# A change to a kernel

A Trainium2 kernel in raw Bass. Each change is traced through the code before it is run; then its result is given, and at the end why.

## The inputs

From the reference program:

~~~python
kernel_name = 'mk_perceiver_d1_seqx_r4_973fd2'
~~~

The reference program's inputs, by name, type and shape:

~~~text
x: float32 [16, 64, 512]
ctx_1024: float32 [16, 1601, 256]
L0_xattn_Wq: float32 [512, 512]
L0_xattn_bq: float32 [512]
L0_xattn_Wk: float32 [256, 512]
L0_xattn_bk: float32 [512]
L0_xattn_Wv: float32 [256, 512]
L0_xattn_bv: float32 [512]
L0_xattn_Wkv_dca: float32 [256, 1024]
L0_xattn_bkv_dca: float32 [1024]
L0_xattn_qn_w: float32 [32]
L0_xattn_qn_b: float32 [32]
L0_xattn_kn_w: float32 [32]
L0_xattn_kn_b: float32 [32]
L0_xattn_kn_dca_w: float32 [32]
L0_xattn_kn_dca_b: float32 [32]
L0_xattn_Wo: float32 [512, 512]
L0_xattn_bo: float32 [512]
L0_attn_Wq: float32 [512, 512]
L0_attn_Wk: float32 [512, 128]
L0_attn_Wv: float32 [512, 128]
L0_attn_Wo: float32 [512, 512]
L0_ffn_w_gate_router: float32 [8, 512]
L0_ffn_w_gate_proj: float32 [8, 192, 512]
L0_ffn_w_up_proj: float32 [8, 192, 512]
L0_ffn_w_down_proj: float32 [8, 512, 192]
~~~

## The kernel

This version passes the check below. Parts that the changes do not touch are left out, as marked.

~~~python
from contextlib import ExitStack
import concourse.bass as bass
from concourse import mybir
ALU = mybir.AluOpType
ACT = mybir.ActivationFunctionType
AX_X = mybir.AxisListType.X
F32 = mybir.dt.float32
F32R = mybir.dt.float32r
U32 = mybir.dt.uint32
I32 = mybir.dt.int32
P = 128
B, SQ, D = 16, 64, 512
SK, DC, DCA = 1601, 256, 16
H, HD = 16, 32
T = B * SQ
NT = T // P
KD = D // P
KC = DC // P
SM = SK - DCA
CH = -(-SM // P)
LAST = CH - 1
LM = SM - LAST * P
DCA_ROW = 64
PAIRS = H // 2
GROUPS = H // 4
VW1 = HD + 1
VBUFS = 6
TAIL_ROWS, DCA_ROWS = (0, 64), (DCA_ROW, 0)
TAIL, PROJ, UNITS = LAST, 2 * CH - 1, 2 * CH
GROUP = [[u + CH * half for u in ((2 * n, 2 * n + 1) if n < 5 else (10, 11, 12))] for half in range(2) for n in range(6)]
GR = len(GROUP)
KV = 4
E_, F = 8, 192
GATE_UP = KD * 2 * F
WHALF = GATE_UP + D
WBLOCK = 2 * WHALF
REGION = T
TILES = 2 * T // P + E_ - 1
SLOT_ROWS = (E_ + 1) * REGION
TOK, TOK_S, GAIN, WEIGHT, FIRST, HIGH, RSTD, SHIFT, ROW = range(D, D + 9)
PICK = 2
CONSTS = P + 2 * NT + 2 * E_ + 2 * TILES + 1
SPARE = 3 * T
SCALE = HD ** -0.5
LN_EPS = 1e-5
HEAD_EPS = 1e-6
MASKED = -1e30
SAFE_SCORE = 0.001
TABLES = "natural_log_exp_and_others"
def head_view(ap):
    return ap.rearrange("p (h d) -> p h d", d=HD)
def spread(ap, n):
    return ap.unsqueeze(2).to_broadcast([ap.shape[0], ap.shape[1], n])
class Sems:
    def __init__(self, nc, ctx, phase):
        self.nc, self.ctx, self.phase, self.made = nc, ctx, phase, {}
    def __getitem__(self, name):
        if name not in self.made:
            self.made[name] = self.ctx.enter_context(self.nc.semaphore(f"{self.phase}_{name}"))
        return self.made[name]
def transposes(pe, bank, src, ident, n=KD):
    for k in range(n):
        last = pe.transpose(bank[:, k * P:(k + 1) * P], src[:, k * P:(k + 1) * P], ident)
    return last
def product(pe, bank, lhs, rhs):
    n = rhs.shape[1]
    for k in range(n):
        last = pe.matmul(bank, lhs[:, k, :], rhs[:, k, :], start=(k == 0), stop=(k == n - 1))
    return last
def split_product(pe, bank, terms, exact=()):
    todo = list(exact)
    for lhi, llo, rhi, rlo in terms:
        todo += [(lhi, rhi), (lhi, rlo), (llo, rhi)]
    for n, (lhs, rhs) in enumerate(todo):
        last = pe.matmul(bank, lhs, rhs, start=(n == 0), stop=(n == len(todo) - 1))
    return last
def rsqrt_seed(nc, act, seed, log, v, eps, done, count):
    nc.scalar.activation(log, v, ACT.Ln, bias=eps).then_inc(done, 1)
    act.wait_ge(done, count)
    return nc.scalar.activation(seed, log, ACT.Exp, scale=-0.5)
def rsqrt_refine(nc, dve, out, tmp, v, eps, seed, first, second, count):
    nc.vector.scalar_tensor_tensor(out=tmp, in0=v, scalar=eps, in1=seed, op0=ALU.add, op1=ALU.mult).then_inc(first, 1)
    dve.wait_ge(first, count)
    nc.vector.scalar_tensor_tensor(out=tmp, in0=tmp, scalar=-0.5, in1=seed, op0=ALU.mult, op1=ALU.mult).then_inc(second, 1)
    dve.wait_ge(second, count)
    return nc.vector.scalar_tensor_tensor(out=out, in0=tmp, scalar=1.5, in1=seed, op0=ALU.add, op1=ALU.mult)
EARLY = 2
def early_buffer(c):
    return c % 2
LANDING = ((0, 4), (4, 8), (8, LAST))
def load_context(sp, io, g, b, free=None):
# ... lines 92 to 98 left out
def prepare(nc, io, g, psum):
    with ExitStack() as ctx:
# ... lines 101 to 145 left out
        with nc.Block() as block:
# ... lines 147 to 171 left out
            def _(act):
                act.preload_act_table_set(TABLES)
                act.dma_start(g.ident[:], io["ident"]).then_inc(s["ident"], 16)
# ... lines 175 to 234 left out
            def _(pool):
                pool.sem_inc(s["qsq"], 2)
                def square(i, u):
                    pool.wait_ge(s["qb"], done(i, u))
                    pool.wait_ge(s["qrd"], before(i, u))
                    nc.gpsimd.tensor_tensor(sq[:, u], qc[:, u], qc[:, u], ALU.mult).then_inc(s["qsq"], 1)
# ... lines 241 to 267 left out
            def _(dve):
# ... lines 269 to 288 left out
                def normalise_x(i, u):
                    t = i * 2 + u
                    dve.wait_ge(s["trx"], before(i, u))
                    nc.vector.tensor_scalar(xn[:, u], g.x[:, t, 0:D], mv[:, t, 0:1], rs[:].unsqueeze(2)[:, t, :],
                                            ALU.subtract, ALU.mult).then_inc(s["xn"], 1)
                def center(w):
                    rows, n = w.shape[0], w.shape[1] // HD
                    sums = msum[:].rearrange("p k h -> p (k h)")[0:rows, 0:n]
                    link(nc.vector.tensor_reduce(sums, head_view(w), AX_X, ALU.add))
                    link(nc.vector.scalar_tensor_tensor(out=head_view(w), in0=spread(sums, HD), scalar=-1.0 / HD,
                                                        in1=head_view(w), op0=ALU.mult, op1=ALU.add))
# ... lines 300 to 302 left out
                def score_range():
                    dve.wait_ge(s["norms"], 16)
                    for n in range(2):
                        last = nc.vector.tensor_tensor(cross[:, n], norms[:, 2:6, :], norms[:, n:n + 1, :].to_broadcast([1, 4, HD]),
                                                       ALU.mult)
                    link(last)
                    link(nc.vector.tensor_tensor(cross, cross, cross, ALU.mult))
                    nc.vector.tensor_reduce(peak[:], cross, AX_X, ALU.max)
                    link(nc.vector.tensor_reduce(power[:], cross, AX_X, ALU.add))
                    link(nc.vector.tensor_scalar(power[:, 0, 0:4:2], peak[:, 0, 0:4:2], 1.25 * HD / 15, None, ALU.mult))
# ... lines 313 to 315 left out
                    link(nc.vector.tensor_scalar(power[:, 0, 0:1], power[:, 0, 0:1], SAFE_SCORE ** 2 / (SCALE ** 2 * HD * 15),
# ... lines 317 to 336 left out
                def scale_heads(i, u):
# ... lines 338 to 342 left out
                    nc.vector.scalar_tensor_tensor(out=head_view(qn[:, u]), in0=head_view(qc[:, u]), scalar=HD ** 0.5,
                                                   in1=spread(qr[:, u], HD), op0=ALU.mult, op1=ALU.mult).then_inc(s["qm"], 1)
# ... lines 345 to 380 left out
            def _(pe):
                for stage in ("trx", "qp", "trq"):
                    pe.sem_inc(s[stage], 2)
                pe.wait_ge(s["ident"], 16)
                def turn_x(i, u):
                    pe.wait_ge(s["xn"], done(i, u))
                    pe.wait_ge(s["xe"], before(i, u))
                    transposes(pe, psum[:, u, :], xn[:, u, :], g.ident[:]).then_inc(s["trx"], 1)
                def project(i, u, first=False):
                    pe.wait_ge(s["xe"], done(i, u))
                    pe.wait_ge(s["qb"], before(i, u))
                    for k in range(KD):
                        if first:
# ... lines 394 to 396 left out
                def turn_heads(i, u):
                    pe.wait_ge(s["qm"], done(i, u))
                    pe.wait_ge(s["qe"], before(i, u))
                    transposes(pe, psum[:, 4 + u, :], qn[:, u, :], g.ident[:]).then_inc(s["trq"], 1)
# ... lines 401 to 433 left out
def score_maxima(nc, io, g, psum):
    K_BANK, TR_BANK, S_BANK, M_BANK = 0, 1, 2, 4
    with ExitStack() as ctx:
# ... lines 437 to 466 left out
        with nc.Block() as block:
# ... lines 468 to 483 left out
            def _(pe):
                def chunk(b, c, w):
# ... lines 486 to 493 left out
                    transposes(pe, psum[:, TR_BANK, :], kn, g.ident[:]).then_inc(s["tr"], 1)
# ... lines 495 to 505 left out
                def finish(b):
# ... lines 507 to 509 left out
                    pe.transpose(psum[0:2 * PAIRS, M_BANK, 0:P], best[:].rearrange("p n q -> p (n q)"), g.ident[:])\
# ... lines 511 to 529 left out
            def _(dve):
                links = s["link"]
                def start(b):
                    nc.vector.memset(queries[:], 0.0).then_inc(s["clear"], 1)
                    dve.wait_ge(s["clear"], b + 1)
                    for i in range(4):
                        rows, at = slice(i * HD, (i + 1) * HD), slice(i * SQ, (i + 1) * SQ)
                        nc.vector.tensor_copy(queries[rows, :, at], g.q[rows, :, bass.ds(b * SQ, SQ)]).then_inc(s["q"], 1)
                    nc.vector.memset(best[:, 0], MASKED).then_inc(s["fresh"], 1)
                def chunk(b, c, w):
# ... lines 540 to 543 left out
                    nc.vector.tensor_tensor(sq[0:w], kc[0:w], kc[0:w], ALU.mult).then_inc(links, 1)
# ... lines 545 to 550 left out
                    nc.vector.scalar_tensor_tensor(out=head_view(kn[0:w]), in0=head_view(kc[0:w]), scalar=HD ** 0.5,
                                                   in1=spread(kr[0:w], HD), op0=ALU.mult, op1=ALU.mult).then_inc(s["km"], 1)
# ... lines 553 to 564 left out
                def finish(b):
                    dve.wait_ge(s["sc"], (b + 1) * (CH + 1))
                    reduce(best[:, 1], DCA).then_inc(s["second"], 1)
                    dve.wait_ge(s["second"], b + 1)
                    nc.vector.tensor_scalar(best[:], best[:], -1.0, None, ALU.mult).then_inc(s["neg"], 1)
# ... lines 570 to 572 left out
def cross_attention(nc, io, g, psum):
    K_BANK, V_BANK, TR_BANK, S_BANK, O_BANK = 0, 1, 2, 3, 7
    S_PLACES = (S_BANK, S_BANK + 2, V_BANK)
    with ExitStack() as ctx:
# ... lines 577 to 619 left out
        def batches(eng, name, first, steps):
            def run(guarded):
                first(guarded)
# ... lines 623 to 649 left out
        def normalise(b, wait, engine):
            for n, dst in enumerate((g.ctx, od)):
                engine.tensor_tensor(dst[:], o_sb[:, n, :, 0:HD], spread(rinv[:, n], HD), ALU.mult).then_inc(s["onp"], 1)
            wait.wait_ge(s["onp"], b * 2 + 2)
            engine.tensor_tensor(g.ctx[:], g.ctx[:], od[:], ALU.add).then_inc(s["on"], 1)
        with nc.Block() as block:
            @block.sync
            def _(sp):
                def second_values(i, half):
                    rows = slice(DCA_ROWS[half], DCA_ROWS[half] + DCA)
                    sp.wait_ge(s["pv"], unit(i, same_tail((TAIL, UNITS - 1)[half])))
                    sp.dma_start(g.v_last[rows, half, 1, :, 0:HD],
# ... lines 662 to 683 left out
                def blanks(e, n):
                    sp.dma_start(io["slots"][bass.ds(e * REGION, n * 2 * P), :].rearrange("(a p) c -> a p c", a=n),
# ... lines 686 to 712 left out
            def _(act):
# ... lines 714 to 730 left out
                def k_evac(i, n):
# ... lines 732 to 734 left out
                    if tail(n):
                        for half, first in enumerate(TAIL_ROWS):
                            act.wait_ge(s["sc"], unit(i, same_tail((TAIL, UNITS - 1)[half])))
                            last = nc.scalar.activation(k32[:, 2 + half, :, first:first + LM], bank[:, :, first:first + LM],
# ... lines 739 to 743 left out
                def v_evac(i, n):
# ... lines 745 to 747 left out
                    if tail(n):
                        for half in range(2):
                            rows = slice(half * 64, half * 64 + 64)
                            act.wait_ge(s["pv"], unit(i, same_tail((TAIL, UNITS - 1)[half])))
                            last = nc.scalar.copy(g.v_last[rows, half, 0, :, 0:HD], bank[rows])
# ... lines 753 to 778 left out
                def first(guarded):
# ... lines 780 to 821 left out
                batches(act, "act", first, steps)
            @block.gpsimd
            def _(pool):
# ... lines 825 to 835 left out
                def square(i, n):
# ... lines 837 to 839 left out
                    nc.gpsimd.tensor_tensor(sq[:, buf(n)], kc[:, buf(n)], kc[:, buf(n)], ALU.mult).then_inc(s["ksq"], 1)
# ... lines 841 to 847 left out
                def first(guarded):
# ... lines 849 to 865 left out
                batches(pool, "pool", first, steps)
# ... lines 867 to 869 left out
            def _(dve):
# ... lines 871 to 882 left out
                def k_norm(i, n):
# ... lines 884 to 889 left out
                    nc.vector.scalar_tensor_tensor(out=head_view(kn[:, buf(n)]), in0=head_view(kc[:, buf(n)]),
                                                   scalar=HD ** 0.5, in1=spread(kr[:, buf(n)], HD),
                                                   op0=ALU.mult, op1=ALU.mult).then_inc(s["km"], 1)
                def queries(b, i, u, guarded):
                    dve.wait_ge(s["sc"], unit(i, u))
                    for rows, cols in blocks:
                        nc.vector.tensor_copy(g.qbd[rows, :, cols], g.q[rows, :, bass.ds(b * SQ, SQ)]).then_inc(s["qb"], 1)
# ... lines 897 to 899 left out
                def second_keys(i, half):
                    first = DCA_ROWS[half]
                    dve.wait_ge(s["sc"], unit(i, same_tail((TAIL, UNITS - 1)[half])))
                    nc.vector.tensor_copy(k32[:, 2 + half, :, first:first + DCA],
# ... lines 904 to 912 left out
                def first(guarded):
# ... lines 914 to 927 left out
                def first_norm(u):
# ... lines 929 to 932 left out
                    nc.vector.tensor_scalar(kc[:, u], g.x[:, u, 0:D], g.ln["mv"][:, u, 0:1], g.ln["rs"][:, u],
                                            ALU.subtract, ALU.mult).then_inc(s["wxn"], 1)
# ... lines 935 to 952 left out
                batches(dve, "dve", first, steps)
            @block.tensor
            def _(pe):
# ... lines 956 to 971 left out
                def turn(i, n):
# ... lines 973 to 975 left out
                    transposes(pe, psum[:, TR_BANK, :], kn[:, buf(n), :], g.ident[:]).then_inc(s["tr"], 1)
                def scores(i, u, j, guarded, values_done=None, turned_done=None):
# ... lines 978 to 999 left out
                    for n in range(GROUPS):
                        for a in range(2):
                            rows = slice(a * 2 * HD, (a + 1) * 2 * HD)
                            last = pe.matmul(out[n][a], k32[rows, k_buf(u), n, :], g.qbd[rows, n, :],
# ... lines 1004 to 1022 left out
                def turn_ctx(b):
                    pe.wait_ge(s["on"], b + 1)
                    pe.wait_ge(s["ce"], b + 1)
                    transposes(pe, psum[:, TR_BANK, :], g.ctx[:].rearrange("p q d -> p (q d)"), g.ident[:],
# ... lines 1027 to 1032 left out
                def first(guarded):
# ... lines 1034 to 1080 left out
                batches(pe, "pe", first, steps)
def load_expert(sp, io, raw, e):
    return sp.dma_start(raw, io["experts"][e])
ROUNDS = NT // 2
ROUTE, LOGITS, RANKS = 7, 272, 288
class Route:
    def __init__(self, nc, stack):
        def sb(name, shape, dt=F32):
            return stack.enter_context(nc.sbuf_tensor(f"route_{name}", shape, dt, side="right"))
        R = ROUNDS
# ... lines 1091 to 1094 left out
        self.before = c[:, 0:P]
# ... lines 1096 to 1099 left out
        self.turns, self.firsts = c[:, at:at + TILES], c[:, at + TILES:at + 2 * TILES]
# ... lines 1101 to 1114 left out
        self.chosen = sb("chosen", [P, R, 2, PICK])
        self.pick = sb("pick", [P, R, PICK, 2, E_])
        self.both = sb("both", [P, R, 2, E_])
        self.count = sb("count", [P, R + 1, E_])
        self.rank = sb("rank", [P, R, 2, E_])
        self.found = sb("found", [P, PICK, 2, E_])
        self.place = sb("place", [P, R, PICK, 2])
        self.target = sb("target", [P, R, PICK, 2], U32)
# ... lines 1123 to 1127 left out
        self.tables = {name: sb(f"table_{name}", shape, dt) for name, shape, dt in (
            ("n", [P, E_], F32), ("over", [P, E_, REGION // P], F32), ("jump", [P, E_], F32), ("past", [P, TILES, E_], F32),
            ("expert", [P, TILES], F32), ("where", [P, TILES], F32), ("upper", [P, TILES], F32),
            ("lower", [P, TILES], F32), ("first", [P, TILES], I32), ("index", [P, TILES], I32))}
# ... lines 1132 to 1135 left out
def route_turn(g, pe, i, u, bank):
    transposes(pe, bank, g.x[:, i * 2 + u, 0:D], g.ident[:]).then_inc(g.route.s["tr"], 1)
# ... lines 1138 to 1161 left out
    bank = psum[:, ROUTE, RANKS:RANKS + 3 * E_]
# ... lines 1163 to 1183 left out
def route_scatter(nc, io, g, pool, i):
    r = g.route
    pool.wait_ge(r.s["place"], i + 1)
    for u in range(2):
        for n in range(PICK):
            nc.gpsimd.indirect_dma_start(
                io["slots"][:, :], bass.IndirectOffsetOnAxis(ap=r.target[:, i, n, u:u + 1], axis=0),
                g.x[:, i * 2 + u, :], None).then_inc(r.s["slots"], 16)
def route_stats(nc, g, i, u):
    nc.vector.bn_stats(g.route.st[:, i, u, :], g.x[:, i * 2 + u, 0:D]).then_inc(g.route.s["bs"], 1)
def route_norm(nc, g, dve, i):
# ... lines 1195 to 1204 left out
    nc.vector.scalar_tensor_tensor(out=g.x[:, i * 2:i * 2 + 2, SHIFT], in0=r.mv[:, i, :, 0], scalar=-1.0, in1=rstd,
                                   op0=ALU.mult, op1=ALU.mult)
def route_sums(nc, g, dve, psum):
    r = g.route
    dve.wait_ge(r.s["columns"], 1)
    nc.vector.tensor_scalar(r.sums[:], psum[:, ROUTE, LOGITS:LOGITS + E_], -1.0, None, ALU.mult).then_inc(r.s["sums"], 1)
    r.link(dve, nc.vector.tensor_copy(r.count[:, 0], r.bases))
def route_logits(nc, g, dve, psum, i):
# ... lines 1213 to 1216 left out
    for u in range(2):
        last = nc.vector.scalar_tensor_tensor(out=r.logits[:, i, u], in0=r.sums[:], scalar=r.mv[:, i, u, 0:1],
                                              in1=psum[:, ROUTE, LOGITS + u * E_:LOGITS + (u + 1) * E_],
                                              op0=ALU.mult, op1=ALU.add)
    last.then_inc(r.s["logits"], 1)
def route_top(nc, g, dve, i):
# ... lines 1223 to 1230 left out
    nc.vector.tensor_tensor(r.gap_n[:, i], r.gap[:, i], g.x[:, i * 2:i * 2 + 2, RSTD], ALU.mult).then_inc(r.s["gap"], 1)
    r.link(dve, nc.vector.tensor_copy(r.chosen[:, i], r.idx[:, i, :, 0:PICK]))
    for n in range(PICK):
# ... lines 1234 to 1236 left out
    nc.vector.tensor_tensor(r.both[:, i], r.pick[:, i, 0], r.pick[:, i, 1], ALU.add).then_inc(r.s["both"], 1)
def route_rows(nc, g, dve, i):
# ... lines 1239 to 1245 left out
    r.link(dve, nc.vector.tensor_tensor(x[:, :, WEIGHT], r.ex[:, i], r.w1[:, i], ALU.mult))
    nc.vector.tensor_tensor(x[:, :, GAIN], r.w1[:, i], x[:, :, WEIGHT], ALU.subtract)
def route_place(nc, g, dve, psum, i):
    r = g.route
    dve.wait_ge(r.s["pf"], i + 1)
    bank = psum[:, ROUTE, RANKS:RANKS + 3 * E_]
# ... lines 1252 to 1254 left out
    for n in range(PICK):
        last = nc.vector.tensor_tensor(r.found[:, n], r.pick[:, i, n], r.rank[:, i], ALU.mult)
# ... lines 1257 to 1260 left out
def route_tables(nc, g, dve):
    r, t = g.route, g.route.tables
    r.link(dve, nc.vector.tensor_tensor(t["n"][:], r.count[:, ROUNDS], r.bases, ALU.subtract))
# ... lines 1264 to 1267 left out
    r.link(dve, nc.vector.tensor_scalar(t["jump"][:], t["n"][:], -float(P), float(REGION), ALU.mult, ALU.add))
    for e in range(1, E_):
        r.link(dve, nc.vector.tensor_tensor(t["n"][:, e:e + 1], t["n"][:, e:e + 1], t["n"][:, e - 1:e], ALU.add))
    r.link(dve, nc.vector.tensor_tensor(t["past"][:], t["n"][:].unsqueeze(1).to_broadcast([P, TILES, E_]),
                                        spread(r.turns, E_), ALU.is_le))
    r.link(dve, nc.vector.tensor_reduce(t["expert"][:], t["past"][:], AX_X, ALU.add))
    r.link(dve, nc.vector.tensor_tensor(t["past"][:], t["past"][:], t["jump"][:].unsqueeze(1).to_broadcast([P, TILES, E_]), ALU.mult))
    r.link(dve, nc.vector.tensor_reduce(t["where"][:], t["past"][:], AX_X, ALU.add))
    nc.vector.tensor_tensor(t["first"][:], t["where"][:], r.firsts, ALU.add)
# ... lines 1277 to 1280 left out
def self_attention(nc, io, g, psum):
    VW = HD + 1
    OP, TR, QB, KB, SB, PB = 0, 1, 2, 3, 4, 6
    r, R = g.route, ROUNDS
    with ExitStack() as ctx:
# ... lines 1286 to 1312 left out
        with nc.Block() as block:
            @block.sync
            def _(sp):
# ... lines 1316 to 1320 left out
                sp.wait_ge(r.s["slots"], 16 * (R - 1) * 2 * PICK)
# ... lines 1322 to 1334 left out
            def _(act):
# ... lines 1336 to 1350 left out
                def qv_evac(i, u):
# ... lines 1352 to 1357 left out
                    for b in range(2):
                        rows = slice(b * SQ, (b + 1) * SQ)
                        for r in range(2):
                            last = nc.scalar.copy(vv[rows, u, b ^ r, :, b, 0:HD], bank[rows, r])
# ... lines 1362 to 1405 left out
            def _(dve):
# ... lines 1407 to 1412 left out
                for n, dst in enumerate((g.ctx, g.od)):
                    nc.vector.tensor_tensor(dst[:], g.o_sb[:, n, :, 0:HD], spread(g.rinv[:, n], HD), ALU.mult).then_inc(s["last_np"], 1)
# ... lines 1415 to 1432 left out
                def norm(i, u):
# ... lines 1434 to 1438 left out
                    nc.vector.tensor_scalar(xn[:, u], g.x[:, i * 2 + u, 0:D], mv[:, u, 0:1], rs[:, u],
                                            ALU.subtract, ALU.mult).then_inc(s["xn"], 1)
                def keys(i, u):
# ... lines 1442 to 1444 left out
                    for n in range(KV):
                        rows = slice(n * HD, (n + 1) * HD)
                        last = nc.vector.tensor_copy(kT[rows, u, :, n, :], bank[rows])
                    last.then_inc(s["ke"], 1)
                def softmax(i, u):
                    dve.wait_ge(s["sp"], done(i, u))
                    dve.wait_ge(s["ex"], before(i, u))
                    nc.vector.scalar_tensor_tensor(
                        out=sm[:, u], in0=psum[:, SB:SB + 2, :].rearrange("p a (h t) -> p (a h) t", t=SQ), scalar=SCALE,
                        in1=mask[:].unsqueeze(1).to_broadcast([P, H, SQ]), op0=ALU.mult, op1=ALU.add).then_inc(s["sm"], 1)
# ... lines 1455 to 1459 left out
                def normalise(i, u):
# ... lines 1461 to 1468 left out
                    for a in range(2):
                        bank = psum[:, PB + a, 0:8 * VW].rearrange("p (h n) -> p h n", n=VW)
                        last = nc.vector.tensor_tensor(head_view(co[:, u])[:, 8 * a:8 * a + 8, :], bank[:, :, 0:HD],
                                                       spread(ri[:, u, 8 * a:8 * a + 8], HD), ALU.mult)
# ... lines 1473 to 1523 left out
            def _(pe):
# ... lines 1525 to 1539 left out
                def turn_x(i, u):
# ... lines 1541 to 1545 left out
                    transposes(pe, psum[:, TR, :], xn[:, u, :], g.ident[:]).then_inc(s["trx"], 1)
# ... lines 1547 to 1570 left out
                def scores(i, u):
# ... lines 1572 to 1574 left out
                    for n in range(GROUPS):
                        for j in range(2):
                            rows = slice(j * SQ, (j + 1) * SQ)
                            out = psum[rows, SB + n // 2, :].rearrange("p (v b t) -> p v b t", v=KV, b=2)[:, :, n % 2, :]
                            last = pe.matmul(out, qT[:, u, n, rows], kT[:, u, j], start=True, stop=True)
                    last.then_inc(s["sp"], 1)
                def turn_probs(i, u):
                    pe.wait_ge(s["ex"], done(i, u))
                    for n in range(2):
# ... lines 1584 to 1589 left out
                        transposes(pe, psum[:, (QB, KB)[n], :],
                                   pr[:, u, 8 * n:8 * n + 8, :].rearrange("p h t -> p (h t)"), g.ident[:]).then_inc(s[f"pt{n}"], 1)
                def weighted(i, u):
# ... lines 1593 to 1598 left out
                    for p in range(PAIRS):
                        if p % 4 == 0:
                            pe.wait_ge(s[f"pe{p // 4}"], done(i, u))
                        for j in range(2):
                            rows = slice(j * SQ, (j + 1) * SQ)
                            last = pe.matmul(psum[rows, PB + p // 4, (p % 4) * 2 * VW:(p % 4 + 1) * 2 * VW], pT[:, u, p, rows],
                                             vv[:, u, j, p % 4].rearrange("p b n -> p (b n)"), start=True, stop=True)
                    last.then_inc(s["pv"], 1)
                def turn_out(i, u):
# ... lines 1608 to 1614 left out
                    transposes(pe, psum[:, TR, :], co[:, u, :], g.ident[:]).then_inc(s["trc"], 1)
# ... lines 1616 to 1626 left out
                transposes(pe, psum[:, PB, :], g.ctx[:].rearrange("p q d -> p (q d)"), g.ident[:], 2).then_inc(s["last_ct"], 1)
# ... lines 1628 to 1670 left out
def experts(nc, io, g, psum):
    TR, GU, HT, DN = 0, 2, 4, 6
    XB = 5
    with ExitStack() as ctx:
# ... lines 1675 to 1680 left out
        rows = g.flat[:, 0:XB * ROW].rearrange("p (n d) -> p n d", n=XB)
        xn = g.flat[:, XB * ROW:XB * ROW + 2 * D].rearrange("p (n d) -> p n d", n=2)
# ... lines 1683 to 1685 left out
        total_1 = sb("moe_total", [P, D])
        total = [g.flat[:, XB * ROW + 2 * D:XB * ROW + 3 * D], total_1[:]]
# ... lines 1688 to 1691 left out
        second = sb("moe_second", [P, TILES])
        weight = sb("moe_weight", [P, TILES])
        chosen = sb("moe_chosen", [P, TILES])
        at_first = sb("moe_at_first", [P, TILES], U32)
        at_second = sb("moe_at_second", [P, TILES], U32)
# ... lines 1697 to 1700 left out
        ORDER = (0, 1, 1, 0, 1, 0, 1, 0)
        AFTER = (0, 0, 0, 1, 2, 4, 5, 6)
        LOADS = {5: 5, 6: 6, 8: 7}
        last = ROUNDS - 1
        def raw_turn(e):
            return 1 + sum(ORDER[n] == ORDER[e] for n in range(2, e)) + (ORDER[e] == 0)
        def table(eng, name, j, low, top):
            return eng.value_load(t[name][0:1, j:j + 1], min_val=low, max_val=top)
        with nc.Block() as blk:
            @blk.sync
            def _(sp):
                def load(e):
                    if e == 3:
                        sp.wait_ge(s["rest_lo"], 1)
                    else:
                        sp.wait_ge(s["wlo"], e if e == 2 else e - 1)
                    load_expert(sp, io, raws[ORDER[e]], e).then_inc(s[f"raw{ORDER[e]}"], 16)
                def rows_in(j):
                    first = table(sp, "first", j, 0, SLOT_ROWS - P)
                    if j >= XB:
                        sp.wait_ge(s["total"], j - XB + 1)
                    sp.dma_start(rows[:, j % XB, :], io["slots"][bass.ds(first, P), :]).then_inc(s[f"rows{j % XB}"], 16)
                sp.wait_ge(s["wlo"], 1)
                sp.dma_start(raws[0].rearrange("p (n d) -> p n d", d=D), io["wd_rest"]).then_inc(s["raw0"], 16)
                sp.wait_ge(s["tables"], 1)
                sp.wait_ge(r.s["slots"], 16 * ROUNDS * 2 * PICK)
                for j in range(XB):
                    rows_in(j)
                for e in range(2, 5):
                    load(e)
                for j in range(XB, TILES):
                    rows_in(j)
                    if j in LOADS:
                        load(LOADS[j])
                for n in range(2):
                    sp.wait_ge(s[f"first{n}"], 16 * ((TILES + 1 - n) // 2))
                    sp.wait_ge(s[f"second{n}"], 16 * ((TILES + 1 - n) // 2))
            @blk.gpsimd
            def _(pool):
                route_scatter(nc, io, g, pool, last)
                for j in range(TILES):
                    n = j % 2
                    pool.wait_ge(s["y"], j + 1)
                    if j:
                        pool.wait_ge(s[f"first{1 - n}"], 16 * ((j + 1) // 2))
                    nc.gpsimd.indirect_dma_start(
                        io["out"][:, :], bass.IndirectOffsetOnAxis(ap=at_first[:, j:j + 1], axis=0),
                        y[:, n, :], None).then_inc(s[f"first{n}"], 16)
                    if j >= 2:
                        pool.wait_ge(s[f"second{n}"], 16 * (j // 2))
                    nc.gpsimd.tensor_tensor(total[n], y[:, n, :], rows[:, j % XB, 0:D], ALU.add).then_inc(s["total"], 1)
                    pool.wait_ge(s["total"], j + 1)
                    nc.gpsimd.indirect_dma_start(
                        io["out"][:, :], bass.IndirectOffsetOnAxis(ap=at_second[:, j:j + 1], axis=0),
                        total[n], None, compute_op=ALU.add).then_inc(s[f"second{n}"], 16)
            @blk.scalar
            def _(act):
                def high(e):
                    if e >= 2:
                        act.wait_ge(s[f"raw{ORDER[e]}"], 16 * raw_turn(e))
                    nc.scalar.copy(block(e, 0), raws[ORDER[e]]).then_inc(s["whi"], 1)
                def x_norm(j):
                    act.wait_ge(s[f"rows{j % XB}"], 16 * (j // XB + 1))
                    if j >= 2:
                        act.wait_ge(s["tr"], j - 1)
                    row = rows[:, j % XB, :]
                    nc.scalar.activation(xn[:, j % 2], row[:, 0:D], ACT.Identity, bias=row[:, SHIFT:SHIFT + 1],
                                         scale=row[:, RSTD:RSTD + 1]).then_inc(s["xn"], 1)
                def x_high(j):
                    act.wait_ge(s["tr"], j + 1)
                    if j >= 2:
                        act.wait_ge(s["gu"], j - 1)
                    nc.scalar.copy(x_hi[:, j % 2], psum[:, TR + j % 2, :].rearrange("p (k t) -> p k t", k=KD)).then_inc(s["xhi"], 1)
                def silu(j):
                    act.wait_ge(s["gu"], j + 1)
                    if j >= 2:
                        act.wait_ge(s["hid"], j - 1)
                    nc.scalar.activation(gate[:, j % 2], psum[:, GU + j % 2, 0:F], ACT.Silu).then_inc(s["gate"], 1)
                def h_high(j):
                    act.wait_ge(s["th"], j + 1)
                    if j >= 2:
                        act.wait_ge(s["dn"], j - 1)
                    nc.scalar.copy(h_hi[:, j % 2], psum[:, HT + j % 2, 0:2 * P].rearrange("p (k t) -> p k t", k=2)).then_inc(s["hhi"], 1)
                def scale(j):
                    act.wait_ge(s["dn"], j + 1)
                    act.wait_ge(s["weight"], j + 1)
                    if j >= 2:
                        act.wait_ge(s[f"first{j % 2}"], 16 * (j // 2))
                        act.wait_ge(s["total"], j - 1)
                    nc.scalar.activation(y[:, j % 2], psum[:, DN + j % 2, :], ACT.Identity, scale=weight[:, j:j + 1]).then_inc(s["y"], 1)
                route_evac(nc, g, act, last, 0, psum[:, TR, :])
                route_evac(nc, g, act, last, 1, psum[:, TR + 1, :])
                route_seed(nc, g, act, last)
                high(0)
                route_exp(nc, g, act, last)
                act.preload_act_table(ACT.Silu)
                high(1)
                act.wait_ge(s["raw0"], 16)
                nc.scalar.copy(rest[:, 0].rearrange("p n d -> p (n d)"), raws[0]).then_inc(s["rest_hi"], 1)
                x_norm(0)
                x_norm(1)
                x_high(0)
                x_high(1)
                for j in range(TILES + 1):
                    if 0 < j and j + 1 < TILES:
                        x_high(j + 1)
                    if j + 2 < TILES:
                        x_norm(j + 2)
                    if j < TILES:
                        silu(j)
                    if j:
                        scale(j - 1)
                    if j < TILES:
                        h_high(j)
                    for e in range(2, E_):
                        if AFTER[e] == j:
                            high(e)
            @blk.vector
            def _(dve):
                def x_low(j):
                    dve.wait_ge(s["xhi"], j + 1)
                    if j >= 2:
                        dve.wait_ge(s["gu"], j - 1)
                    nc.vector.tensor_tensor(x_lo[:, j % 2], psum[:, TR + j % 2, :].rearrange("p (k t) -> p k t", k=KD),
                                            x_hi[:, j % 2].bitcast(F32), ALU.subtract).then_inc(s["xlo"], 1)
                def weights(j):
                    dve.wait_ge(s[f"rows{j % XB}"], 16 * (j // XB + 1))
                    row = rows[:, j % XB, :]
                    expert = t["expert"][:, j:j + 1]
                    nc.vector.scalar_tensor_tensor(out=second[:, j:j + 1], in0=row[:, FIRST:FIRST + 1], scalar=expert,
                                                   in1=row[:, GAIN:GAIN + 1], op0=ALU.is_equal, op1=ALU.mult)
                    nc.vector.scalar_tensor_tensor(out=chosen[:, j:j + 1], in0=row[:, HIGH:HIGH + 1], scalar=expert,
                                                   in1=r.all_tokens, op0=ALU.is_equal, op1=ALU.mult).then_inc(s["chosen"], 1)
                    dve.wait_ge(s["chosen"], j + 1)
                    nc.vector.tensor_tensor(at_first[:, j:j + 1], row[:, TOK:TOK + 1], chosen[:, j:j + 1], ALU.add)
                    nc.vector.scalar_tensor_tensor(out=at_second[:, j:j + 1], in0=chosen[:, j:j + 1], scalar=-2.0,
                                                   in1=row[:, TOK_S:TOK_S + 1], op0=ALU.mult, op1=ALU.add)
                    nc.vector.tensor_tensor(weight[:, j:j + 1], second[:, j:j + 1], row[:, WEIGHT:WEIGHT + 1], ALU.add)\
                        .then_inc(s["weight"], 1)
                def hidden(j):
                    dve.wait_ge(s["gate"], j + 1)
                    if j >= 2:
                        dve.wait_ge(s["th"], j - 1)
                    up = psum[:, GU + j % 2, F:2 * F]
                    nc.vector.tensor_tensor(hid[:, j % 2, 0:P], gate[:, j % 2, 0:P], up[:, 0:P], ALU.mult)
                    for n, name in enumerate(("lower", "upper")):
                        last_op = nc.vector.scalar_tensor_tensor(
                            out=hid[:, j % 2, P + n * 64:P + (n + 1) * 64], in0=gate[:, j % 2, P:F],
                            scalar=t[name][:, j:j + 1], in1=up[:, P:F], op0=ALU.mult, op1=ALU.mult)
                    last_op.then_inc(s["hid"], 1)
                def h_low(j):
                    dve.wait_ge(s["hhi"], j + 1)
                    if j >= 2:
                        dve.wait_ge(s["dn"], j - 1)
                    nc.vector.tensor_tensor(h_lo[:, j % 2], psum[:, HT + j % 2, 0:2 * P].rearrange("p (k t) -> p k t", k=2),
                                            h_hi[:, j % 2].bitcast(F32), ALU.subtract).then_inc(s["hlo"], 1)
                def low(e):
                    dve.wait_ge(s["whi"], e + 1)
                    nc.vector.tensor_tensor(block(e, 1), raws[ORDER[e]], block(e, 0).bitcast(F32), ALU.subtract)\
                        .then_inc(s["wlo"], 1)
                route_stats(nc, g, last, 1)
                route_norm(nc, g, dve, last)
                route_logits(nc, g, dve, psum, last)
                route_top(nc, g, dve, last)
                route_rows(nc, g, dve, last)
                route_place(nc, g, dve, psum, last)
                route_tables(nc, g, dve)
                dve.sem_inc(s["tables"], 1)
                low(0)
                low(1)
                x_low(0)
                x_low(1)
                dve.wait_ge(s["rest_hi"], 1)
                nc.vector.tensor_tensor(rest[:, 1].rearrange("p n d -> p (n d)"), raws[0],
                                        rest[:, 0].rearrange("p n d -> p (n d)").bitcast(F32), ALU.subtract).then_inc(s["rest_lo"], 1)
                for j in range(TILES):
                    weights(j)
                    hidden(j)
                    if 0 < j and j + 1 < TILES:
                        x_low(j + 1)
                    h_low(j)
                    for e in range(2, E_):
                        if AFTER[e] == j:
                            low(e)
            @blk.tensor
            def _(pe):
                def turn(j):
                    pe.wait_ge(s["xn"], j + 1)
                    if j >= 2:
                        pe.wait_ge(s["xlo"], j - 1)
                    transposes(pe, psum[:, TR + j % 2, :], xn[:, j % 2, :], g.ident[:]).then_inc(s["tr"], 1)
                def gate_up(j, base, need):
                    pe.wait_ge(s["xhi"], j + 1)
                    pe.wait_ge(s["xlo"], j + 1)
                    pe.wait_ge(s["wlo"], need)
                    if j >= 2:
                        pe.wait_ge(s["hid"], j - 1)
                    terms = [(x_hi[:, j % 2, k, :], x_lo[:, j % 2, k, :], w[:, bass.ds(base + k * 2 * F, 2 * F)],
                              w[:, bass.ds(base + (WHALF + k * 2 * F), 2 * F)]) for k in range(KD)]
                    split_product(pe, psum[:, GU + j % 2, 0:2 * F], terms).then_inc(s["gu"], 1)
                def turn_hidden(j):
                    pe.wait_ge(s["hid"], j + 1)
                    if j >= 2:
                        pe.wait_ge(s["hlo"], j - 1)
                    transposes(pe, psum[:, HT + j % 2, :], hid[:, j % 2, :], g.ident[:], 2).then_inc(s["th"], 1)
                def down(j, base, at):
                    pe.wait_ge(s["hhi"], j + 1)
                    pe.wait_ge(s["hlo"], j + 1)
                    if j == 0:
                        pe.wait_ge(s["rest_hi"], 1)
                        pe.wait_ge(s["rest_lo"], 1)
                    if j >= 2:
                        pe.wait_ge(s["y"], j - 1)
                    hi, lo = (rest[:, n].rearrange("p n d -> p (n d)") for n in range(2))
                    terms = [(h_hi[:, j % 2, 0, :], h_lo[:, j % 2, 0, :], w[:, bass.ds(base + GATE_UP, D)],
                              w[:, bass.ds(base + (WHALF + GATE_UP), D)]),
                             (h_hi[:, j % 2, 1, :], h_lo[:, j % 2, 1, :], hi[:, bass.ds(at, D)], lo[:, bass.ds(at, D)])]
                    split_product(pe, psum[:, DN + j % 2, :], terms).then_inc(s["dn"], 1)
                def steer(j):
                    e = table(pe, "index", j, 0, E_ - 1)
                    return e * WBLOCK, e % (E_ // 2) * D, e + 1 if j < E_ else E_
                for u in range(2):
                    route_turn(g, pe, last, u, psum[:, TR + u, :])
                for u in range(2):
                    route_product(g, pe, psum, last, u)
                route_ranks(g, pe, psum, last)
                pe.wait_ge(s["tables"], 1)
                held = [steer(0)]
                turn(0)
                for j in range(TILES + 1):
                    if j + 1 < TILES:
                        turn(j + 1)
                        held.append(steer(j + 1))
                    if j < TILES:
                        gate_up(j, held[j][0], held[j][2])
                    if j:
                        down(j - 1, held[j - 1][0], held[j - 1][1])
                    if j < TILES:
                        turn_hidden(j)
def build(nc, io):
    with ExitStack() as ctx:
        psum = ctx.enter_context(nc.psum_tensor("psum", [P, 8, 512], F32))
        class Shared:
            pass
        g = Shared()
        g.guards = {}
        def sb(stack, name, shape, dt=F32):
            return stack.enter_context(nc.sbuf_tensor(name, shape, dt))
        g.flat = sb(ctx, "x_sb", [P, NT * ROW])
        g.x = g.flat[:].rearrange("p (t d) -> p t d", d=ROW)
        g.ident = sb(ctx, "ident_sb", [P, P])
        g.cols = sb(ctx, "cols_sb", [P, 12])
        moe = ctx.enter_context(ExitStack())
        with ExitStack() as out_ctx:
            g.bo = sb(out_ctx, "bo_sb", [P, D])
            g.ctxT = sb(out_ctx, "ctxT", [P, 2, 2, T + SQ])
            g.wo = sb(out_ctx, "xa_wo", [P, KD, D])
            g.sa_wq = sb(out_ctx, "sa_wq", [P, KD, D])
            g.sa_wk = sb(out_ctx, "sa_wk", [P, KD, P])
            g.sa_wv = sb(out_ctx, "sa_wv", [P, KD, P])
            g.mask = sb(out_ctx, "mask", [P, SQ])
            g.sa_wo = sb(out_ctx, "sa_wo", [P, KD, D])
            g.kc = sb(out_ctx, "kc", [P, 3, D])
            g.o_sb = sb(out_ctx, "o_sb", [P, 2, PAIRS, VW1])
            g.rinv = sb(out_ctx, "rinv", [P, 2, PAIRS])
            g.od = sb(out_ctx, "od", [P, PAIRS, HD])
            g.ctx = sb(out_ctx, "ctx_sb", [P, PAIRS, HD])
            g.ln = {name: sb(out_ctx, f"sa_{name}", [P, 2, n]) for name, n in (("st", 6), ("mv", 2), ("rs", 1), ("rlog", 1), ("rseed", 1), ("rtmp", 1))}
            g.landed = [out_ctx.enter_context(nc.semaphore(f"context_{n}")) for n in range(len(LANDING) + 1)]
            with ExitStack() as xa:
                g.guard = sb(xa, "guard", [1, 1], I32)
# ... lines 1972 to 1993 left out
def kernel(**inputs):
# ... lines 1995 to 2000 left out
    kv_w = np.concatenate([a["L0_xattn_Wk"], a["L0_xattn_Wv"]], 1).reshape(DC, H, 2, HD)
    kv_b = np.concatenate([a["L0_xattn_bk"], a["L0_xattn_bv"]]).reshape(H, 2, HD)
    dca_w = a["L0_xattn_Wkv_dca"].reshape(DC, 2, D)
    dca_b = a["L0_xattn_bkv_dca"].reshape(2, D)
    def by_pair(v):
        return v.reshape((G2, 4, 2, HD) + v.shape[1:]).swapaxes(1, 2).reshape((KD, P) + v.shape[1:])
    rows = np.arange(P)
    tail_rows = [((rows >= first) & (rows < first + LM)).astype(f32) for first in TAIL_ROWS]
    dca_rows = [((rows >= first) & (rows < first + DCA)).astype(f32) for first in DCA_ROWS]
    cols = np.stack([np.tile(a[f"L0_xattn_{n}"], 4) for n in ("qn_w", "qn_b", "kn_w", "kn_b", "kn_dca_w", "kn_dca_b")]
                    + [tail_rows[0], dca_rows[0], np.full(P, HD * HEAD_EPS, f32), np.full(P, LN_EPS, f32),
                       tail_rows[1], dca_rows[1]], 1)
    context = a["ctx_1024"]
    tails = np.zeros((B // 2, DC, P), f32)
    for half, first in enumerate(TAIL_ROWS):
        tails[:, :, first:first + LM] = context[half::2, LAST * P:SM].transpose(0, 2, 1)
    wd = a["L0_ffn_w_down_proj"].transpose(0, 2, 1)
    gate_up = np.concatenate([a["L0_ffn_w_gate_proj"], a["L0_ffn_w_up_proj"]], 1).transpose(0, 2, 1)
    gate_up = gate_up.reshape(E_, KD, P, 2 * F).swapaxes(1, 2).reshape(E_, P, GATE_UP)
    tokens = np.arange(NT)[None] * P + rows[:, None]
    arrays = {
        "x": a["x"].reshape(T, D),
        "y": context[:, :SM].transpose(0, 2, 1),
        "y_tail": tails,
        "yd": context[:, SM:].transpose(2, 0, 1).reshape(DC, B * DCA),
        "wq": a["L0_xattn_Wq"], "bq": a["L0_xattn_bq"],
        "wk": kv_w[:, :, 0].reshape(DC, D), "wv": kv_w[:, :, 1].reshape(DC, D), "bk": kv_b[:, 0].reshape(D),
        "wkd": dca_w[:, 0], "wvd": dca_w[:, 1], "bkd": dca_b[0],
        "bv": np.concatenate([by_pair(kv_b[:, 1].reshape(D)), by_pair(dca_b[1])], 0).T,
        "wo": by_pair(a["L0_xattn_Wo"]), "bo": a["L0_xattn_bo"],
        "cols": cols,
        "norms": np.concatenate([a[f"L0_xattn_{n}"] for n in ("qn_w", "qn_b", "kn_w", "kn_b", "kn_dca_w", "kn_dca_b")])[None],
        "select": np.stack([np.ones(P), np.zeros(P), tail_rows[0], dca_rows[0], tail_rows[1], dca_rows[1]]).reshape(3, 2, P)
                    .swapaxes(0, 1).reshape(2, 3 * P).astype(f32),
        "ident": np.eye(P, dtype=f32),
        "mask": np.where(np.arange(SQ)[None] <= rows[:, None] % SQ, 0.0, MASKED).astype(f32),
        "sa_wq": a["L0_attn_Wq"].reshape(D, KV, 4, HD).swapaxes(1, 2).reshape(D, D),
        "sa_wk": a["L0_attn_Wk"], "sa_wv": a["L0_attn_Wv"],
        "sa_wo": a["L0_attn_Wo"].reshape(KV, 2, 2, HD, D).transpose(1, 0, 2, 3, 4).reshape(D, D),
        "wr": a["L0_ffn_w_gate_router"].T,
        "experts": np.concatenate([gate_up, wd[:, 0:P]], 2),
        "wd_rest": np.concatenate([wd[:E_ // 2, P:F], wd[E_ // 2:, P:F]], 1).swapaxes(0, 1),
        "blank": np.stack([np.concatenate([np.zeros((P, D), f32)] + [np.broadcast_to(v, P)[:, None].astype(f32) for v in
                                           (SPARE + rows, SPARE + (n + 1) * P + rows, 0, 0, -1, -1, 0, 0)], 1)
                           for e in range(E_ + 1) for n in (e % 2 * 2, e % 2 * 2 + 1)]).reshape(E_ + 1, 2 * P, ROW),
        "route": np.concatenate([(rows[:, None] < rows[None]).astype(f32)]
                                + [np.broadcast_to(v, (P, v.shape[-1])).astype(f32) for v in
                                   (np.stack([tokens, tokens + 2 * T], 2).reshape(P, 2 * NT), np.arange(E_), np.arange(E_) * REGION,
                                    np.arange(TILES), np.arange(TILES) * P, np.full(1, T))], 1),
    }
    arrays = {f"in_{k}": np.ascontiguousarray(v) for k, v in arrays.items()}
    nc = bacc.Bacc("TRN2", target_bir_lowering=False, num_devices=1)
    io = {k[3:]: nc.dram_tensor(k, v.shape, F32, kind="ExternalInput").ap() for k, v in arrays.items()}
    io["out"] = nc.dram_tensor("out_dram", (SPARE + 5 * P, D), F32, kind="ExternalOutput").ap()
    io["slots"] = nc.dram_tensor("slots_dram", (SLOT_ROWS, ROW), F32, kind="Internal").ap()
    io["shift"] = nc.dram_tensor("shift_dram", (B, 2 * PAIRS, P), F32, kind="Internal").ap()
    io["vd"] = nc.dram_tensor("vd_dram", (B * DCA, D), F32, kind="Internal").ap()
    build(nc, io)
    r = run_bass_kernel_spmd(nc, [arrays], core_ids=[0])
    return r.results[0]["out_dram"][:T].reshape(B, SQ, D)
~~~

## The check

Each version is built for the chip and then run in the instruction-level simulator with its race detector on. The run must end, and the outputs must be finite and agree with the reference within bounds. A version can fail by a data race, a semaphore race, a deadlock, NaN or inf, wrong values, a read of memory that it has not written, or a refusal by the build. The simulator fills memory that was never written with NaN and refuses most reads of bytes that still belong to an earlier tile.

## Change 1, to the kernel above

~~~diff
--- before.py
+++ after.py
@@ -1741,15 +1741,12 @@
                 for j in range(TILES):
                     n = j % 2
                     pool.wait_ge(s["y"], j + 1)
-                    if j:
-                        pool.wait_ge(s[f"first{1 - n}"], 16 * ((j + 1) // 2))
                     nc.gpsimd.indirect_dma_start(
                         io["out"][:, :], bass.IndirectOffsetOnAxis(ap=at_first[:, j:j + 1], axis=0),
                         y[:, n, :], None).then_inc(s[f"first{n}"], 16)
-                    if j >= 2:
-                        pool.wait_ge(s[f"second{n}"], 16 * (j // 2))
-                    nc.gpsimd.tensor_tensor(total[n], y[:, n, :], rows[:, j % XB, 0:D], ALU.add).then_inc(s["total"], 1)
                     pool.wait_ge(s["total"], j + 1)
+                    if j:
+                        pool.wait_ge(s[f"first{1 - n}"], 16 * ((j + 1) // 2))
                     nc.gpsimd.indirect_dma_start(
                         io["out"][:, :], bass.IndirectOffsetOnAxis(ap=at_second[:, j:j + 1], axis=0),
                         total[n], None, compute_op=ALU.add).then_inc(s[f"second{n}"], 16)
@@ -1786,7 +1783,6 @@
                     act.wait_ge(s["weight"], j + 1)
                     if j >= 2:
                         act.wait_ge(s[f"first{j % 2}"], 16 * (j // 2))
-                        act.wait_ge(s["total"], j - 1)
                     nc.scalar.activation(y[:, j % 2], psum[:, DN + j % 2, :], ACT.Identity, scale=weight[:, j:j + 1]).then_inc(s["y"], 1)
                 route_evac(nc, g, act, last, 0, psum[:, TR, :])
                 route_evac(nc, g, act, last, 1, psum[:, TR + 1, :])
@@ -1854,6 +1850,12 @@
                         dve.wait_ge(s["dn"], j - 1)
                     nc.vector.tensor_tensor(h_lo[:, j % 2], psum[:, HT + j % 2, 0:2 * P].rearrange("p (k t) -> p k t", k=2),
                                             h_hi[:, j % 2].bitcast(F32), ALU.subtract).then_inc(s["hlo"], 1)
+                def add_rows(j):
+                    dve.wait_ge(s["dn"], j + 1)
+                    if j >= 2:
+                        dve.wait_ge(s[f"second{j % 2}"], 16 * (j // 2))
+                    nc.vector.scalar_tensor_tensor(out=total[j % 2], in0=psum[:, DN + j % 2, :], scalar=weight[:, j:j + 1],
+                                                   in1=rows[:, j % XB, 0:D], op0=ALU.mult, op1=ALU.add).then_inc(s["total"], 1)
                 def low(e):
                     dve.wait_ge(s["whi"], e + 1)
                     nc.vector.tensor_tensor(block(e, 1), raws[ORDER[e]], block(e, 0).bitcast(F32), ALU.subtract)\
@@ -1879,9 +1881,12 @@
                     if 0 < j and j + 1 < TILES:
                         x_low(j + 1)
                     h_low(j)
+                    if j:
+                        add_rows(j - 1)
                     for e in range(2, E_):
                         if AFTER[e] == j:
                             low(e)
+                add_rows(TILES - 1)
             @blk.tensor
             def _(pe):
                 def turn(j):
@@ -1911,6 +1916,7 @@
                         pe.wait_ge(s["rest_lo"], 1)
                     if j >= 2:
                         pe.wait_ge(s["y"], j - 1)
+                        pe.wait_ge(s["total"], j - 1)
                     hi, lo = (rest[:, n].rearrange("p n d -> p (n d)") for n in range(2))
                     terms = [(h_hi[:, j % 2, 0, :], h_lo[:, j % 2, 0, :], w[:, bass.ds(base + GATE_UP, D)],
                               w[:, bass.ds(base + (WHALF + GATE_UP), D)]),
@@ -2041,7 +2047,7 @@
         "experts": np.concatenate([gate_up, wd[:, 0:P]], 2),
         "wd_rest": np.concatenate([wd[:E_ // 2, P:F], wd[E_ // 2:, P:F]], 1).swapaxes(0, 1),
         "blank": np.stack([np.concatenate([np.zeros((P, D), f32)] + [np.broadcast_to(v, P)[:, None].astype(f32) for v in
-                                           (SPARE + rows, SPARE + (n + 1) * P + rows, 0, 0, -1, -1, 0, 0)], 1)
+                                           (SPARE + (n + 4) * P + rows, SPARE + n * P + rows, 0, 0, -1, -1, 0, 0)], 1)
                            for e in range(E_ + 1) for n in (e % 2 * 2, e % 2 * 2 + 1)]).reshape(E_ + 1, 2 * P, ROW),
         "route": np.concatenate([(rows[:, None] < rows[None]).astype(f32)]
                                 + [np.broadcast_to(v, (P, v.shape[-1])).astype(f32) for v in
@@ -2051,7 +2057,7 @@
     arrays = {f"in_{k}": np.ascontiguousarray(v) for k, v in arrays.items()}
     nc = bacc.Bacc("TRN2", target_bir_lowering=False, num_devices=1)
     io = {k[3:]: nc.dram_tensor(k, v.shape, F32, kind="ExternalInput").ap() for k, v in arrays.items()}
-    io["out"] = nc.dram_tensor("out_dram", (SPARE + 5 * P, D), F32, kind="ExternalOutput").ap()
+    io["out"] = nc.dram_tensor("out_dram", (SPARE + 8 * P, D), F32, kind="ExternalOutput").ap()
     io["slots"] = nc.dram_tensor("slots_dram", (SLOT_ROWS, ROW), F32, kind="Internal").ap()
     io["shift"] = nc.dram_tensor("shift_dram", (B, 2 * PAIRS, P), F32, kind="Internal").ap()
     io["vd"] = nc.dram_tensor("vd_dram", (B * DCA, D), F32, kind="Internal").ap()
~~~

### Trace

1. The diff, hunk by hunk.
 - Pool loop: the wait on `first{1-n}` moves from before the first scatter to before the second. The Pool `tensor_tensor` into `total[n]` goes, with its `second{n}` wait.
 - ACT `scale`: the wait `total >= j - 1` goes.
 - DVE: new `add_rows(j)` reads `psum[:, DN + j % 2, :]`, `weight[:, j:j+1]` and `rows[:, j % XB, 0:D]`, writes `total[j % 2]`, and increments `total`.
 - DVE loop: `add_rows(j - 1)` after `h_low(j)`, and `add_rows(TILES - 1)` after the loop.
 - PE `down`: extra wait `total >= j - 1` for j >= 2.
 - Host: blank rows now carry `SPARE + (n + 4) * P + rows` and `SPARE + n * P + rows`; `out` grows to `SPARE + 8 * P` rows.

2. Constants: T = 1024, NT = 8, TILES = 16 + 7 = 23, SPARE = 3072, XB = 5. `total` now has one incrementer, DVE, which gives one step per tile. Its waiters are Pool (`j + 1`), SP (`j - XB + 1`) and PE (`j - 1`). No other `then_inc(s["total"], 1)` remains.

3. Operands of `add_rows`. `in0` is a [128, 512] fp32 PSUM bank; `in1` and the scalar are in SBUF, and so is the output. The Trainium skill's PSUM page allows VectorE one tensor input from PSUM, and there is one. All operands start at partition 0. The value is weight * down + row, which is what `y + rows` gave, since `y` is the Identity activation scaled by the same weight.

4. Does DVE read `weight[:, j]` before its own write has landed? The VectorE page says a same-engine read after write is not safe by program order. `add_rows(j)` waits on `dn >= j + 1`; `down(j)` waits on `pe.wait_ge(s["hlo"], j + 1)`, which `h_low(j)` raises on completion. `h_low(j)` is issued after `weights(j)`, and the queue is strict FIFO. The last write in `weights(j)` has `hidden(j)` and `h_low(j)` behind it, and then a full round trip through PE. The same chain covers the final tile, j = 22. Closed by the `hlo` wait in `down`.

5. Rows reuse. SP overwrites slot `j % XB` after `total >= j - XB + 1`: rows 5 lands after `add_rows(0)`. Earlier readers of slot 0 are `x_norm(0)`, which precedes `tr`, the gate/up product and `dn`, and `weights(0)`, covered by step 4. `add_rows` finds its row landed, because `weights(j)` waited on `rows{j % XB}` on the same engine. Closed.

6. DN banks. `down(2)` overwrites bank 6 and waits for `y >= 1` and `total >= 1`: both readers of tile 0. For j = 12 it waits for 11 and 11, the readers of tile 10; for j = 22, 21 and 21, tile 20. The overwrite is ordered against both engines by the added `pe.wait_ge(s["total"], j - 1)`.

7. Can ACT `scale(j)` and DVE `add_rows(j)` read one bank together? The PSUM page counts ScalarE and VectorE reads of one bank and quadrant as a collision. In iteration j ACT issues `silu(j)`, `scale(j - 1)`, `h_high(j)`. DVE's `h_low(j)` waits `hhi >= j + 1`, so `scale(j - 1)` is behind it in time before `add_rows(j - 1)` starts. That covers tiles 0 to 21. For tile 22 the call stands after the loop, and `h_low(22)` only gives `hhi >= 23`, which precedes `scale(22)`. Both then wait on `dn >= 23`, with nothing between them. It is a read against a read, on the same data: no ordering of it changes a value, though on silicon the bank rule is broken once. Whether the detector reports read against read is not shown. This stays open as a risk.

8. Buffer `y`. Its only reader is now the first scatter. `scale(j)` waits for `first{j % 2} >= 16 * (j // 2)`: for j = 2, 16, so scatter 0 is done; for j = 22, 176, which is 11 scatters, tiles 0 to 20 even. The removed `total` wait protected the Pool add, which is gone. Closed.

9. Buffer `total`. `add_rows(j)` waits `second{j % 2} >= 16 * (j // 2)`: for j = 2, 16, so accumulate 0 has finished reading; for j = 22, 176. Pool waits `total >= j + 1` before its DMA. `total[0]` lies in `g.flat`, where `x` was; the last `route_scatter` reads that through DMA. SP waits all `slots` before `rows_in`, and DVE waits for rows, so the scatter is finished. Closed.

10. DRAM `out`, real rows. For a token's lower expert, `at_first` = tok and `at_second` = tok + 2048. For its higher one, `chosen` = 1024 gives tok + 1024 and tok. Accumulate j must follow every first scatter of earlier tiles. The opposite parity: j = 1 waits `first0 >= 16`, j = 2 `first1 >= 16`, j = 22 `first1 >= 176`, eleven odd tiles. The same parity is covered by `scale(j)`'s wait, passed on through `y`. Scatter j itself touches other tokens than accumulate j, since a tile holds one expert. Scatter j + 1 may overlap accumulate j, but a low write in j + 1 belongs to a token whose higher expert comes later. Closed.

11. `out`, blank rows. Scatters j - 1 and j may now be in flight together; j - 2 is done. Previously all blanks shared `SPARE + rows`, which needed the removed order. Now `n + 4` separates neighbours: within a region the blocks alternate between two n; the next region uses the other pair. The unused tiles lie in region 8, after region 7, with pair 0, 1 against 2, 3. An empty expert still takes one tile of its own region, so it does not put equal pairs side by side. Firsts take rows SPARE + 4P up to SPARE + 8P - 1, accumulates SPARE to SPARE + 4P - 1: disjoint and inside 8P. Only `[:T]` is returned.

12. Semaphore counts of the DMAs. `first{n}` has one DMA in flight at a time: scatter j follows `y(j)`, which followed completion of j - 2. `second{n}` likewise, through `add_rows` and `total`. The DMA page's warning about two flights on one semaphore does not bite.

13. Deadlock. `down(j)` in PE iteration j + 1 needs `add_rows(j - 2)`, in DVE iteration j - 1. That needs `down(j - 2)` in PE iteration j - 1 and accumulate j - 4. `low(7)` in DVE iteration 6 sits behind `add_rows(5)`, needing `down(5)` in PE iteration 6; `gate_up(7)` comes in iteration 7. `load(7)` follows `rows_in(8)`, needing `total >= 4`, that is `add_rows(3)` in DVE iteration 4, and `wlo >= 6`, `low(5)` in the same iteration. `x_norm(j + 2)` needs `add_rows(j - 3)`, iteration j - 2. After the loop, `add_rows(22)` needs `down(22)` from PE iteration 23, which waits only `add_rows(20)`. No cycle.

14. Weighing. The riskiest new access is `add_rows` on the DN bank beside `scale`: closed by `hhi` for 22 tiles, and a bare read against read on the last. The blank-row order that was dropped is replaced by the new spare rows. No certain fault was found; the forecast is a pass, with the last tile's shared bank as the main doubt.

Verdict before the run: it passes the check (chance of passing: 80 in 100).

### Result

The version failed with a data race.

~~~text
PsumBankConflict: PSUM bank conflict (core 0): DVE READ(psum) and the earlier Activation READ(psum) both use PSUM bank 6, partitions 0-31, and nothing orders them: the earlier instruction is Activation instruction #2209 and engine DVE is only synchronized with Activation instructions through #2208.
Prior Instruction I-23806 : ACT Activation wait:S[moe_first0]>=176 out=[dt.float32@route_y_set:[[1024, 128], [1, 512]]] in=[dt.float32@psum_set+3072:[[4096, 128], [1, 512]], 0, dt.float32@moe_weight_set+22:[[23, 128], [1, 1]], 0] func=ActivationFunctionType.Identity  update:S[moe_y]++1
Current Instruction I-24391 : DVE TensorScalarPtr wait:S[moe_second0]>=176 out=[dt.float32@x_sb_set+3624:[[4160, 128], [1, 512]]] in=[dt.float32@psum_set+3072:[[4096, 128], [1, 512]], dt.float32@moe_weight_set+22:[[23, 128], [1, 1]], dt.float32@x_sb_set+1040:[[4160, 128], [1, 512]]] op0=AluOpType.mult reverse0=False op1=AluOpType.add reverse1=False apply_transpose=False is_tensor_scalar_addr=False is_scalar_tensor_tensor=True is_tensor_tensor_scan=False negate_second_output=False  update:S[moe_total]++1
~~~

## Trying a fix

Step 7 found this. `x_sb_set+3624` is `total[0]`, `x_sb_set+1040` row slot 2, `moe_weight_set+22` tile 22. Activation #2209 is `scale(22)`; DVE is synchronized only through #2208, `h_high(22)`. `add_rows` itself must wait for `y`.

~~~diff
--- before.py
+++ after.py
@@ -1853,4 +1853,5 @@
                 def add_rows(j):
                     dve.wait_ge(s["dn"], j + 1)
+                    dve.wait_ge(s["y"], j + 1)
                     if j >= 2:
                         dve.wait_ge(s[f"second{j % 2}"], 16 * (j // 2))
~~~

`scale(j)` raises `y` to `j + 1` on completion, so the new wait orders its read of the DN bank before the read in `add_rows(j)`, tile 22 included. For earlier tiles `hhi` already implied it. No cycle arises: `scale(22)` needs `first0` at 176 and never `add_rows(22)`. What remains is a hidden fault in the last scatters or accumulates, which the run may not have reached; their rows and counts look sound. Chance of passing: 91 in 100.

The patched version passed the check.

The run confirms that the wait on `y` orders the two reads for tile 22 and that the rest of the change passes the check; the patched version was not run on a chip. It cures the fault and keeps the change. Given up is only a possible overlap of the two last reads. A wait on `y` just before `add_rows(TILES - 1)` would also serve, and `add_rows`'s `dn` wait is now implied.

## Why change 1 failed

The PSUM page of the Trainium skill decides the case: two engines may not touch one bank and quadrant unordered, two reads included. Before the change ACT alone read the DN bank, and Pool added from `y` in SBUF. A run on a chip could go wrong too: the page measured ScalarE and VectorE reads raising `PSUM_COLLISION`, mostly with wrong data; whether the two overlap in time here was not run.

The trace in hindsight. Step 7 reached the exact pair and then went wrong in weighing it: "It is a read against a read, on the same data: no ordering of it changes a value". The PSUM page it had just cited says that colliding readers mostly get wrong data, so the absence of a write did not make the pair harmless where the reads overlap.

It also left open "Whether the detector reports read against read is not shown". The check's text does not name bank conflicts, but the page's rule includes two reads, and the result counts this one as a data race. The printed tail, `add_rows(TILES - 1)` with only `hhi >= 23` behind it, showed an unordered pair on every schedule.

Step 14 repeated the error in "No certain fault was found"; step 7's own finding should have decided the forecast. The operand check of step 3 and the deadlock counts of step 13 hold, and the patched version passed with `add_rows` and the new spare rows in place.

To carry over. When a second engine starts reading a PSUM bank and quadrant that another engine already reads, require an ordering for every tile, the peeled last call included. Reads of one bank and quadrant by two engines conflict as much as a read and a write.
